# A change to a kernel

A Trainium2 kernel in Tile. Each change is traced through the code before it is run; then its result is given, and at the end why.

## The inputs

The reference program's inputs, by name, type and shape:

~~~text
x: float32 [3750, 256]
src: int32 [60000]
dst: int32 [60000]
edge_type_8: int32 [60000]
L0_gnn_conv_weights: float32 [8, 4, 256, 64]
L0_gnn_attn_l: float32 [8, 4, 64]
L0_gnn_attn_r: float32 [8, 4, 64]
L0_gnn_h_bias: float32 [256]
L0_ffn_attention_mask: float32 [8, 1, 1, 512]
L0_ffn_wr: float32 [256, 1]
L0_ffn_br: float32 [1]
L0_ffn_w1: float32 [256, 1024]
L0_ffn_b1: float32 [1024]
L0_ffn_w2: float32 [1024, 256]
L0_ffn_b2: float32 [256]
L1_gnn_W: float32 [256, 256]
L1_gnn_att_src: float32 [4, 64]
L1_gnn_att_dst: float32 [4, 64]
L1_gnn_bias: float32 [256]
L1_ffn_Wr: float32 [256, 8]
L1_ffn_br: float32 [8]
L1_ffn_W1: float32 [8, 256, 512]
L1_ffn_b1: float32 [8, 512]
L1_ffn_W2: float32 [8, 512, 256]
L1_ffn_b2: float32 [8, 256]
L1_ffn_gamma: float32 [256]
L1_ffn_beta: float32 [256]
L2_gnn_Wq: float32 [256, 256]
L2_gnn_bq: float32 [256]
L2_gnn_Wk: float32 [256, 256]
L2_gnn_bk: float32 [256]
L2_gnn_Wv: float32 [256, 256]
L2_gnn_bv: float32 [256]
L2_gnn_Wskip: float32 [256, 256]
L2_gnn_bskip: float32 [256]
L2_gnn_gamma: float32 [256]
L2_gnn_beta: float32 [256]
L2_ffn_gate_w: float32 [256, 8]
L2_ffn_gate_b: float32 [8]
L2_ffn_w1: float32 [8, 256, 1024]
L2_ffn_b1: float32 [8, 1024]
L2_ffn_w2: float32 [8, 1024, 256]
L2_ffn_b2: float32 [8, 256]
L3_gnn_W1: float32 [256, 256]
L3_gnn_b1: float32 [256]
L3_gnn_W2: float32 [256, 256]
L3_gnn_b2: float32 [256]
L3_gnn_a: float32 [1]
L3_ffn_gate_w: float32 [256, 16]
L3_ffn_gate_b: float32 [16]
L3_ffn_w1: float32 [16, 256, 512]
L3_ffn_b1: float32 [16, 512]
L3_ffn_w2: float32 [16, 512, 256]
L3_ffn_b2: float32 [16, 256]
L3_ffn_gamma: float32 [256]
L3_ffn_beta: float32 [256]
~~~

## The kernel

This version passes the check below. Parts that the changes do not touch are left out, as marked.

~~~python
# ... lines 1 to 3 stand in the diff
import concourse.bass as bass
import concourse.tile as tile
from concourse import mybir
from concourse.bass import ds
from concourse.masks import make_identity
F32 = mybir.dt.float32
BF16 = mybir.dt.bfloat16
I32 = mybir.dt.int32
U32 = mybir.dt.uint32
AF = mybir.ActivationFunctionType
ALU = mybir.AluOpType
AX = mybir.AxisListType
ET = mybir.EngineType
PSUM = bass.MemoryType.PSUM
DRAM = bass.MemoryType.DRAM
P = 128
N = 3750
NT = 30
NLAST = N - (NT - 1) * P
NP = NT * P
D = 256
E = 60000
EP, EC = 125, 480
NCH = 560
NB, BP = 5, 112
GC = 7
RB = 112
TD = 17
NV = TD + 1
SPLIT = 5
JS = 5
NQ = NV + SPLIT + JS
NCB = NQ * NT
CAPS = (90, 38, 30, 25, 23, 21, 19, 18, 17, 16, 15, 15, 14, 14, 13, 13, 12,
        12, 12, 11, 11, 11, 11, 10, 10, 10, 10, 10, 10, 3)
TILE_OF = [t for t, n in enumerate(CAPS) for _ in range(n)]
# ... lines 40 to 43 left out
HS = NT // 2
BIG = 1.0e30
TINY = 1.0e-37
PAD_KEY = 4096
PAD_LOC = 1024.0
def flat(ap, pat="p a b -> p (a b)"):
    return ap.rearrange(pat)
class Gnn:
    AHEAD = 2
    def __init__(self, tc, ins, out):
        self.tc, self.nc, self.ins, self.out = tc, tc.nc, ins, out
# ... lines 55 to 60 left out
    def pools(self, stack, **spec):
        got = []
        for name, bufs in spec.items():
            if bufs < 0:
                got.append(stack.enter_context(self.tc.tile_pool(name=name, bufs=-bufs, space=PSUM)))
            else:
                got.append(stack.enter_context(self.tc.tile_pool(name=name, bufs=bufs)))
        return got
    def regs(self, row, engine, max_val):
        _, vals = self.nc.values_load_multi_w_load_instructions(
            row, engines=[engine], min_val=0, max_val=max_val,
            skip_runtime_bounds_check_because="bounded by how the row is built on chip")
        return vals
    def load_w(self, pool, w, name):
        t = pool.tile([P, w.shape[0] // P, w.shape[1]], F32, name=name)
        self.nc.sync.dma_start(t, w.rearrange("(c p) n -> p c n", p=P))
        return t
    def load_row(self, pool, v, name, parts=P):
        t = pool.tile([parts, v.shape[0]], F32, name=name)
        self.nc.sync.dma_start(t, v.partition_broadcast(parts))
        return t
    def ln_stats(self, pool, src, name):
        nc = self.nc
        mv = pool.tile([P, NT, 2], F32, name=name + "_mv")
        rstd = pool.tile([P, NT], F32, name=name + "_rstd")
        st = pool.tile([P, NT, 6], F32, name=name + "_st")
# ... lines 87 to 92 left out
    def row_stats(self, mv, st, src, t):
        self.nc.vector.bn_stats(st, src[:, t, :])
        self.nc.vector.bn_aggr(mv[:, t, :], st)
# ... lines 96 to 98 left out
    def x_stats(self):
        mv = self.kept([P, NT, 2], F32, "x_mv")
        rstd = self.kept([P, NT], F32, "x_rstd")
        return mv, rstd
    def normed(self, out, src, stats, t):
        mv, rstd = stats
        self.nc.vector.tensor_scalar(out, src[:, t, :], mv[:, t, 0:1], rstd[:, t:t + 1],
                                     op0=ALU.subtract, op1=ALU.mult)
    def transposed(self, out, src, pp):
        ps = pp.tile([P, 2, P], F32, name="xT_ps")
# ... lines 109 to 119 left out
    def scatter(self, table, idx, src, group):
        inst = self.nc.gpsimd.indirect_dma_start(
            out=table, out_offset=bass.IndirectOffsetOnAxis(ap=idx, axis=0), in_=src, in_offset=None)
        self.tc.declare_no_dep(inst.ins, group=group, reason="scatters to different rows")
        self.tc.add_to_no_dep_group(group, inst.ins)
# ... lines 125 to 130 left out
        self.dram = stack.enter_context(self.tc.tile_pool(name="dram", bufs=1, space=DRAM))
        c = self.const
        self.ident = c.tile([P, P], F32, name="ident")
        make_identity(nc, self.ident)
        self.iota = c.tile([P, P], F32, name="iota")
        nc.gpsimd.iota(self.iota, pattern=[[1, P]], base=0, channel_multiplier=0,
                       allow_small_or_imprecise_dtypes=True)
        self.iota_p = c.tile([P, 1], F32, name="iota_p")
        nc.gpsimd.iota(self.iota_p, pattern=[[0, 1]], base=0, channel_multiplier=1,
                       allow_small_or_imprecise_dtypes=True)
        self.eps = c.tile([P, 1], F32, name="eps")
# ... lines 142 to 144 left out
        self.before = c.tile([P, P], F32, name="before")
        nc.vector.tensor_scalar(self.before, self.iota, self.iota_p, None, op0=ALU.is_gt)
        self.after = c.tile([P, P], F32, name="after")
        nc.vector.tensor_scalar(self.after, self.iota, self.iota_p, None, op0=ALU.is_lt)
# ... lines 149 to 163 left out
        ps = pp.tile([P, 2, P], F32, name="bin_ps")
# ... lines 165 to 176 left out
        end = pool.tile([parts, nb], F32, name="bin_end")
# ... lines 178 to 187 left out
        nc.gpsimd.iota(ids, pattern=[[1, n]], base=0, channel_multiplier=0,
                       allow_small_or_imprecise_dtypes=True)
        acc = pool.tile([1, n], F32, name="ct_acc")
# ... lines 191 to 193 left out
        nc.vector.tensor_scalar(out, acc, float(top), None, op0=ALU.min)
    def counting_sort(self, keep, rec, key_op, nb, tab, name, pad_rec=None):
        nc = self.nc
        row = keep.tile([EP, EC], I32, name=name + "_row")
# ... lines 198 to 230 left out
                slot = pool.tile([EP, EC], I32, name="slot")
                nc.vector.tensor_copy(slot, pos)
                hi = pool.tile([EP, EC], I32, name="hi")
# ... lines 234 to 236 left out
        group = self.new_group()
# ... lines 238 to 242 left out
        lo = pool.tile(list(key.shape), I32, name=name + "_lo")
        nc.vector.tensor_scalar(lo, key, 127, None, op0=ALU.bitwise_and)
        hi = pool.tile(list(key.shape), I32, name=name + "_hi")
        nc.vector.tensor_scalar(hi, key, 12, None, op0=ALU.arith_shift_right)
        nc.vector.scalar_tensor_tensor(out, hi, PAD_LOC, lo, op0=ALU.mult, op1=ALU.add)
# ... lines 248 to 281 left out
    def block_places(self, tab):
        nc = self.nc
        self.put_dram = self.dram.tile([EP, 2, EC], I32, name="put_dram")
        with ExitStack() as st:
# ... lines 286 to 292 left out
            T, S = new("T"), new("S")
# ... lines 294 to 386 left out
        nc.gpsimd.iota(ids, pattern=[[bp, nb]], base=0, channel_multiplier=1,
                       allow_small_or_imprecise_dtypes=True)
        ge = pool.tile([bp, nb, NT], F32, name=nm + "ge")
# ... lines 390 to 400 left out
        first, last = got
        nc.vector.scalar_tensor_tensor(first, ids, float(P), first, op0=ALU.mult, op1=ALU.add)
        nc.vector.tensor_scalar(first, first, float(E), None, op0=ALU.min)
# ... lines 404 to 406 left out
        at = pool.tile([bp, nb], I32, name=nm + "first2")
        nc.vector.tensor_scalar(at, first, 2.0, None, op0=ALU.mult)
# ... lines 409 to 420 left out
        nc.vector.tensor_scalar(kT, kT, float(PAD_KEY), None, op0=ALU.add)
# ... lines 422 to 436 left out
                junk = work.tile([EP, EC], F32, name="junk")
# ... lines 438 to 465 left out
            g0 = pool.tile([P, NCH], I32, name="g0")
# ... lines 467 to 471 left out
            self.g0_dram = self.dram.tile([P, NCH], I32, name="g0_dram")
# ... lines 473 to 517 left out
    def segments(self, pool, pp, kT, dT):
        nc = self.nc
        S = 3 * P + 1
# ... lines 521 to 532 left out
        last = self.dram.tile([NCH + 1], F32, name="key_last")
# ... lines 534 to 547 left out
        for H in (4, 8):
            B = RB // H
# ... lines 550 to 571 left out
    def dst_onehot(self, pool, c0):
        nc = self.nc
        rows = pool.tile([P, GC * P], BF16, name="rows")
        nc.sync.dma_start(rows, self.dl_dram[c0 * P:(c0 + GC) * P].partition_broadcast(P))
        t = pool.tile([P, GC * P], F32, name="ohT")
        nc.vector.tensor_scalar(t, rows, self.iota_p, None, op0=ALU.is_equal)
        return t
    def heads(self, pool, H):
        nc, B = self.nc, RB // H
# ... lines 581 to 589 left out
        same = pool.tile([RB, RB], F32, name="hd_same")
        nc.vector.tensor_scalar(same, hr, hc, None, op0=ALU.is_equal)
# ... lines 592 to 596 left out
    def attention(self, acc, table, idx, row, W, H, select, logits, with_max=False):
        nc = self.nc
        B, DH = RB // H, D // H
        C = 2 * B + 1
        S = 3 * P + 1
# ... lines 602 to 614 left out
                        gt = gp.tile([P, GC, wide], F32, name="gt")
# ... lines 616 to 621 left out
                    seg = sp.tile([RB, S], F32, name="seg_b")
                    ends = sp.tile([RB, 2 * C + 2], F32, name="ends_b")
# ... lines 624 to 669 left out
                    less = sp.tile([RB, H], F32, name="less")
# ... lines 671 to 674 left out
                    fac = sp.tile([P, H], F32, name="fac")
# ... lines 676 to 683 left out
        nc, DH = self.nc, D // H
        for i, gt in enumerate(gts):
# ... lines 686 to 706 left out
    def sum_to_nodes(self, acc, table, idx, loc, ct, width, finish, G=5, bufs=3):
# ... lines 708 to 715 left out
                    gt = gp.tile([P, G, width], F32, name="gt")
# ... lines 717 to 729 left out
        nc, ins = self.nc, self.ins
        R, H, DH = 8, 4, 64
        RH = R * H
# ... lines 733 to 752 left out
                xn = xp.tile([P, D], F32, name="xn")
                self.normed(xn, self.x, stats, t)
                xT = xp.tile([P, 2, P], F32, name="xT")
# ... lines 756 to 772 left out
        nc, R, H = self.nc, 8, 4
        self.feat = self.dram.tile([NP * R, D + H], F32, name="l0_feat")
        self.er_dram = self.dram.tile([P, NT * R * H], F32, name="l0_er_dram")
        with ExitStack() as st:
            pool, = self.pools(st, l0er=1)
            er = pool.tile([P, NT, R * H], F32, name="l0_er")
            def beside():
                self.over = self.edges.tile([EP, 1], F32, name="over")
                self.chunks_by_dst(tab, CAPS)
                self.block_places(tab)
# ... lines 783 to 785 left out
        nc, ins = self.nc, self.ins
        R, H, DH = 8, 4, 64
        RH = R * H
        feat = self.feat
# ... lines 790 to 794 left out
                er = tp.tile([P, NT, RH], F32, name="l0_er")
                nc.sync.dma_start(flat(er), self.er_dram)
                g0 = tp.tile([P, NCH], I32, name="g0")
# ... lines 798 to 803 left out
                def select(c, tiles):
                    ohT = self.dst_onehot(ohp, c)
                    ps = pp.tile([P, GC, RH], F32, name="er_ps")
                    for j in range(GC):
                        nc.tensor.matmul(ps[:, j, :], ohT[:, j * P:(j + 1) * P],
                                         flat(er[:, ds(tiles[j], 1), :]), start=True, stop=True)
                    return c, ps
                def logits(out, gt, sel):
                    c, ps = sel
                    s = wp.tile([P, GC, R, H], F32, name="sel")
                    nc.vector.tensor_tensor(s, ps.rearrange("p g (r h) -> p g r h", r=R),
                                            toh[:, c:c + GC].unsqueeze(3).to_broadcast([P, GC, R, H]), ALU.mult)
                    l = wp.tile([P, GC, H], F32, name="l")
                    nc.vector.tensor_reduce(l, s.rearrange("p g r h -> p g h r"), AX.X, ALU.add)
                    nc.vector.tensor_tensor(l, l, gt[:, :, D:D + H], ALU.add)
                    nc.vector.scalar_tensor_tensor(out, l, 0.2, l, op0=ALU.mult, op1=ALU.max)
# ... lines 820 to 973 left out
                    def select(c, tiles):
                        ohT = self.dst_onehot(ohp, c)
                        ps = pp.tile([P, GC, H], F32, name="ad_ps")
                        for j in range(GC):
                            nc.tensor.matmul(ps[:, j, :], ohT[:, j * P:(j + 1) * P],
                                             node[:, ds(tiles[j], 1), :H].rearrange("p a h -> p (a h)"),
                                             start=True, stop=True)
                        return ps
                    def logits(out, gt, ps):
                        l = wp.tile([P, GC, H], F32, name="l")
                        nc.vector.tensor_tensor(l, ps, gt[:, :, D:D + H], ALU.add)
                        nc.vector.scalar_tensor_tensor(out, l, 0.2, l, op0=ALU.mult, op1=ALU.max)
# ... lines 986 to 1015 left out
    def l1_ffn(self):
        nc, ins = self.nc, self.ins
        X, F, T = 8, 512, 3
# ... lines 1019 to 1158 left out
                    def select(c, tiles):
                        ohT = self.dst_onehot(ohp, c)
                        ps = pp.tile([P, GC + 1, D], F32, name="q_ps")
                        for j in range(GC):
                            nc.tensor.matmul(ps[:, j, :], ohT[:, j * P:(j + 1) * P],
                                             flat(q[:, ds(tiles[j], 1), :]), start=True, stop=True)
                        return ps
                    def logits(out, gt, ps):
                        k = gt[:, :, D:]
                        nc.vector.tensor_tensor(k, k, ps[:, :GC], ALU.mult)
                        nc.vector.tensor_reduce(out, k.rearrange("p g (h d) -> p g h d", h=H), AX.X, ALU.add)
# ... lines 1170 to 1327 left out
    def l2_ffn(self, entry):
        nc, ins = self.nc, self.ins
        X, F = 8, 1024
# ... lines 1331 to 1333 left out
        ROWS = CCH * P
        with ExitStack() as st:
# ... lines 1336 to 1363 left out
            with ExitStack() as st2:
                ep, xp, pp, tp = self.pools(st2, f2e=2, f2w=2, f2p=-2, f2tp=-2)
                half = ROWS // 2
                for x in range(X):
                    w1 = self.load_w(ep, ins["L2_ffn_w1"][x], "f2_w1")
                    w2 = self.load_w(ep, ins["L2_ffn_w2"][x], "f2_w2")
                    b1 = ep.tile([P, FC], F32, name="f2_b1")
                    nc.sync.dma_start(b1, ins["L2_ffn_b1"][x].rearrange("(c p) -> p c", p=P))
                    b2 = self.load_row(ep, ins["L2_ffn_b2"][x], "f2_b2")
                    xT = xp.tile([P, 2, ROWS], F32, name="xT")
# ... lines 1374 to 1377 left out
                    hT = xp.tile([P, FC, ROWS], F32, name="hT")
                    for f in range(FC):
                        for q in range(2):
# ... lines 1381 to 1384 left out
                            nc.scalar.activation(hT[:, f, q * half:(q + 1) * half], ps, AF.Relu,
                                                 bias=b1[:, f:f + 1], scale=1.0)
                    for c in range(CCH):
# ... lines 1388 to 1390 left out
                        nc.vector.tensor_tensor(y, ps, b2, ALU.add)
                        r0 = x * ROWS + c * P
                        nc.sync.dma_start(ytab[r0:r0 + P], y)
            with ExitStack() as st2:
                cp, wp = self.pools(st2, f2c=1, f2o=2)
                G, FMAX = 5, 3.4028234663852886e38
                fill = {}
                for v in (0.0, 1e4, -1e4):
                    fill[v] = cp.tile([P, G, D], F32, name=f"fill{len(fill)}")
                    nc.vector.memset(fill[v], v)
                for t0 in range(0, NT, G):
                    y = wp.tile([P, G, D], F32, name="yg")
                    for j in range(G):
                        self.gather(y[:, j, :], ytab, back[:, t0 + j:t0 + j + 1])
                    nc.vector.tensor_tensor(y, y, wt[:, t0:t0 + G].unsqueeze(2).to_broadcast([P, G, D]), ALU.mult)
                    bad = wp.tile([P, G, D], F32, name="bad", bufs=3)
                    nc.vector.tensor_tensor(bad, y, y, ALU.not_equal)
                    nc.vector.copy_predicated(y, bad.bitcast(I32), fill[0.0])
                    for op, lim, v in ((ALU.is_gt, FMAX, 1e4), (ALU.is_lt, -FMAX, -1e4)):
                        bad = wp.tile([P, G, D], F32, name="bad", bufs=3)
# ... lines 1411 to 1416 stand in the diff
        with ExitStack() as outer:
            keep, = self.pools(outer, l3=1)
            self.load_by_src(keep)
            stats = self.ln_stats(keep, self.x, "l3")
            a = self.load_row(keep, ins["L3_gnn_a"], "l3_a")
            inv = {}
            W = D + 1
            acc = keep.tile([P, NT + 1, W], F32, name="l3_accu")
            def ones(gt, c0, g):
                nc.scalar.copy(gt[:, :, D], self.ones[:, :g])
            def inverse(name):
                r = keep.tile([P, NT], F32, name="l3_" + name)
                has = keep.tile([P, NT], F32, name="l3_has" + name)
                nc.vector.tensor_scalar(has, acc[:, :NT, D], 0.0, None, op0=ALU.is_gt)
                nc.vector.tensor_scalar(r, acc[:, :NT, D], 1.0, None, op0=ALU.max)
                nc.vector.reciprocal(r, r)
# ... lines 1433 to 1482 left out
    def l3_ffn(self, entry):
        nc, ins = self.nc, self.ins
        X, F, K = 16, 512, 2
# ... lines 1486 to 1488 left out
        with ExitStack() as st:
# ... lines 1490 to 1589 left out
            T = 3
            wp, pp = self.pools(st, f3o=3, f3op=-3)
            for t0 in range(0, NT, T):
                y = wp.tile([P, T, D], F32, name="f3_yall")
                nc.sync.dma_start(y, xtab[t0 * P:(t0 + T) * P].rearrange("(t p) d -> p t d", p=P))
                mv, rstd = wp.tile([P, T, 2], F32, name="f3_ymv"), wp.tile([P, T], F32, name="f3_yr")
                for t in range(t0, t0 + T):
# ... lines 1597 to 1607 left out
                    bn = wp.tile([P, 6], F32, name="bn")
                    self.row_stats(mv, bn, y, t - t0)
                self.inverse_std(rstd, mv)
                for t in range(t0, t0 + T):
                    row, x = y[:, t - t0, :], self.x[:, t, :]
                    nc.vector.scalar_tensor_tensor(row, row, mv[:, t - t0, 0:1], gamma, op0=ALU.subtract, op1=ALU.mult)
                    nc.vector.scalar_tensor_tensor(x, row, rstd[:, t - t0:t - t0 + 1], x, op0=ALU.mult, op1=ALU.add)
                self.store(t0, t0 + T)
class Regular(Gnn):
    AHEAD = 3
    behind = None
    def dst_onehot(self, pool, c0):
        nc = self.nc
        rows = pool.tile([P, GC * P], BF16, name="rows")
        nc.sync.dma_start(rows, self.dl_dram[c0 * P:(c0 + GC) * P].partition_broadcast(P))
        t = pool.tile([P, GC * P], F32, name="ohT", bufs=2)
        nc.scalar.activation(t, rows, AF.Abs, bias=self.iota_p, scale=-1.0)
        nc.scalar.activation(t, t, AF.Relu, bias=self.ones[:, 0:1], scale=-1.0)
        return t
    def onehot(self, wp, c):
        nc = self.nc
        oh = wp.tile([P, GC, P], F32, name="oh")
        for j in range(GC):
            nc.scalar.activation(oh[:, j, :], self.iota, AF.Abs, bias=self.dloc[:, c + j:c + j + 1],
# ... lines 1632 to 1647 stand in the diff
            st.enter_context(self.tc.manual_schedule(engines={ET.DVE, ET.PE, ET.Activation, ET.Pool}))
            gts, sel, weights, batch = {}, {}, {}, {}
            def joins(k):
                return k > 0 and TILE_OF[k] == TILE_OF[k - 1]
            def starts(k):
                return k == len(TILE_OF) or k % B == 0 or not joins(k)
            def fetch(g):
                gts[g] = gp.tile([P, GC, wide], F32, name="gt")
                for j in range(GC):
                    k = g * GC + j
                    self.gather(gts[g][:, j, :row], table, idx[:, k:k + 1])
            def choose(g):
                sel[g] = select(g * GC, TILE_OF[g * GC:(g + 1) * GC])
            def make_logits(g):
                if g % NG == 0:
                    c0 = g * GC
# ... lines 1664 to 1666 left out
                    seg = sp.tile([RB, S], F32, name="seg_b")
# ... lines 1668 to 1692 left out
            def softmax_2(batch):
# ... lines 1694 to 1709 left out
                if joins(batch["c0"]):
                    al = sp.tile([RB, 1], F32, name="al")
                    nc.vector.scalar_tensor_tensor(al, xs[:, B:B + 1], mc[:, 0:1], ends[:, 2 * C:2 * C + 1],
                                                   op0=ALU.subtract, op1=ALU.mult)
                    nc.scalar.activation(al, al, AF.Exp)
                prev = sp.tile([RB, 1], F32, name="prev")
                nc.vector.tensor_copy(prev, mc[:, P - 1:])
                m = None
                if with_max:
                    nc.tensor.transpose(m_ps, mc, self.ident[:RB, :RB])
                    m = wp.tile([P, B, H], F32, name="m")
                    nc.vector.tensor_tensor(m, m_ps.rearrange("p (h b) -> p b h", h=H),
                                            self.is_last[:, batch["c0"]:batch["c0"] + B].unsqueeze(2)
                                            .to_broadcast([P, B, H]), ALU.mult)
                weights[batch["c0"] // B] = dict(w=w, m=m, al=al, ends=ends, bank=bank)
            def scale_rows(g):
                s, j0, gt = weights[g // NG], g % NG * GC, gts[g]
                wj = s["w"][:, j0:j0 + GC, :]
                rows = gt[:, :, :D].rearrange("p g (h d) -> p g h d", h=H)
                nc.vector.tensor_tensor(rows, rows, wj.unsqueeze(3).to_broadcast([P, GC, H, DH]), ALU.mult)
                nc.scalar.copy(gt[:, :, D:D + H], wj)
# ... lines 1731 to 1737 stand in the diff
                for j in range(GC):
                    k = g * GC + j
                    if starts(k):
                        if len(ready) == SUMS:
                            add()
# ... lines 1743 to 1749 stand in the diff
                nc.vector.tensor_scalar(at, self.iota[:RB], ends[:, 2 * C + 1:], None, op0=ALU.is_equal)
                less = sp.tile([RB, H], F32, name="less")
                nc.vector.scalar_tensor_tensor(less, sh, s["al"], sh, op0=ALU.mult, op1=ALU.subtract)
# ... lines 1753 to 1768 stand in the diff
                if g + 1 < ALL:
                    fetch(g + 1)
                new = g % NG == 0 and NG <= g < ALL + NG
# ... lines 1772 to 1774 left out
                if g < ALL:
                    make_logits(g)
                if g + 1 < ALL:
# ... lines 1778 to 1783 stand in the diff
                    k = g - NG
                    oh = self.onehot(wp, k * GC)
                    s = weights[k // NG]
                    first = k % NG == 0 and joins(k * GC)
                    if first:
                        f_ps = factor(s)
                    scale_rows(k)
                    while ready:
                        add()
                    if first:
# ... lines 1794 to 1799 stand in the diff
        nc = self.nc
        self.blocks = self.dram.tile([P * NCB, 1], I32, name="blocks")
        with ExitStack() as st:
            with ExitStack() as st2:
                wp, = self.pools(st2, none=1)
                none = wp.tile([P, NCB], I32, name="none")
                nc.gpsimd.memset(none, P)
# ... lines 1807 to 1830 stand in the diff
        got = pool.tile([P, K], I32, name="db_got")
        nc.sync.dma_start(got, self.blocks.rearrange("(p k) a -> p (k a)", p=P)[:, :K])
        part = pool.tile([P, K], I32, name="db_part")
        loc = [pool.tile([P, K], BF16, name=f"db_loc{i}") for i in range(2)]
        nc.vector.tensor_scalar(part, got, 255, None, op0=ALU.bitwise_and)
        nc.vector.tensor_copy(loc[0], part)
        nc.vector.tensor_scalar(part, got, 8, None, op0=ALU.arith_shift_right)
        nc.vector.tensor_scalar(part, part, 127, None, op0=ALU.bitwise_and)
# ... lines 1839 to 1844 stand in the diff
                ohs = []
                for q in sets:
                    k = q * NT + h * HS
                    pair = []
                    for i in range(2):
                        oh = wp.tile([P, P, HS], BF16, name=f"db_oh{i}")
                        nc.vector.tensor_tensor(oh, ids, loc[i][:, k:k + HS].unsqueeze(1)
# ... lines 1852 to 1869 stand in the diff
        with ExitStack() as outer:
            keep, sp, gp, wp, xp, pp, tp, ep = self.pools(outer, l3=1, l3s=4, l3g=5, l3w=2, l3x=2, l3p=-2, l3tp=-1,
                                                          l3ep=-2)
            stats = self.ln_stats(keep, self.x, "l3")
            a = self.load_row(keep, ins["L3_gnn_a"], "l3_a")
            w = [self.load_w(keep, ins[f"L3_gnn_W{i}"], f"l3_W{i}") for i in (1, 2)]
            bias = [self.load_row(keep, ins[f"L3_gnn_b{i}"], f"l3_b{i}") for i in (1, 2)]
            idx = dict(x=self.srci[:, SP0:], m=keep.tile([P, JS * NT], I32, name="l3_idxm"))
            loc = dict(x=self.dloc[:, SP0:], m=keep.tile([P, JS * NT], F32, name="l3_locm"))
            with ExitStack() as st:
                pool, = self.pools(st, l3i=1)
                got = pool.tile([P, JS * NT], I32, name="l3_got")
                nc.scalar.dma_start(got, self.blocks.rearrange("(p k) a -> p (k a)", p=P)[:, NCB - JS * NT:])
                part = pool.tile([P, JS * NT], I32, name="l3_part")
                nc.vector.tensor_scalar(part, got, 255, None, op0=ALU.bitwise_and)
                nc.vector.tensor_copy(loc["m"], part)
                nc.vector.tensor_scalar(part, got, 8, None, op0=ALU.arith_shift_right)
                nc.vector.tensor_scalar(idx["m"], part, -float(TD * P), 0.0, op0=ALU.add, op1=ALU.max)
            two, third = {}, {}
            for n, k in (("x", NT), ("m", TD)):
                two[n] = keep.tile([P, k, 2, D], BF16, name="l3_two" + n)
                third[n] = keep.tile([P, k, D + 2], BF16, name="l3_third" + n)
                nc.vector.memset(third[n][:, :, D:], 1.0)
            def split(n, t, v):
                hm, lo = two[n][:, t], third[n][:, t, :D]
# ... lines 1895 to 1899 left out
            def sums(n, blocks, table, cols):
                rows = []
                for c in range(0, len(cols), G):
                    some = cols[c:c + G]
                    gt = gp.tile([P, G, D + 1], F32, name="gt")
# ... lines 1905 to 1983 left out
            def last(t, v):
                nc.vector.tensor_tensor(v, v, bias[1], ALU.add)
                xn = xp.tile([P, D], F32, name="xn")
                self.normed(xn, self.x, stats, t)
                nc.vector.tensor_tensor(v, v, xn, ALU.add)
                prelu(v)
                nc.vector.tensor_tensor(self.x[:, t, :], self.x[:, t, :], v, ALU.add)
                self.enter(entry, t, xp, ep)
# ... lines 1992 to 2029 left out
~~~

## The check

Each version is built for the chip and then run in the instruction-level simulator with its race detector on. The run must end, and the outputs must be finite and agree with the reference within bounds. A version can fail by a data race, a semaphore race, a deadlock, NaN or inf, wrong values, a read of memory that it has not written, or a refusal by the build. The simulator fills memory that was never written with NaN and refuses most reads of bytes that still belong to an earlier tile. Tile gives a tile its slot at its first write; tiles of one tag take their slots in the order in which the code first writes them, while other ready work may be reordered; a deadlock over slots is found when the kernel is built.

## Change 1, to the kernel above

~~~diff
--- before.py
+++ after.py
@@ -1,3 +1,4 @@
+import itertools
 from contextlib import ExitStack
 import numpy as np
 import concourse.bacc as bacc
@@ -1411,6 +1412,9 @@
                         nc.vector.tensor_scalar(bad, y, lim, None, op0=op)
                         nc.vector.copy_predicated(y, bad.bitcast(I32), fill[v])
                     nc.vector.tensor_tensor(self.x[:, t0:t0 + G, :], self.x[:, t0:t0 + G, :], y, ALU.add)
+                    self.beside_l2_sums()
+    def beside_l2_sums(self):
+        pass
     def l3_gnn(self, entry):
         nc, ins = self.nc, self.ins
         xtab, mtab = (self.dram.tile([NP, D], F32, name="l3_" + n) for n in ("xt", "m"))
@@ -1632,16 +1636,18 @@
                                  scale=-1.0)
         nc.scalar.activation(flat(oh), flat(oh), AF.Relu, bias=self.ones[:, 0:1], scale=-1.0)
         return oh
-    def attention(self, acc, table, idx, row, W, H, select, logits, with_max=False):
+    def attention(self, acc, table, idx, row, W, H, select, logits, with_max=False, bufs=None, sums_bufs=None,
+                  done=None, steps=lambda n: None):
         nc = self.nc
         B, DH = RB // H, D // H
         C = 2 * B + 1
         S = 3 * P + 1
         NG = B // GC
-        SUMS = 4 if H == 4 else 2
+        SUMS = sums_bufs or (4 if H == 4 else 2)
         wide = max(row, W)
         with ExitStack() as st:
-            cp, gp, wp, sp, pt, pg = self.pools(st, at=1, atg=9 if H == 4 else 5, atw=2, ats=2, atp=-2, atsum=-SUMS)
+            cp, gp, wp, sp, pt, pg = self.pools(st, at=1, atg=bufs or (9 if H == 4 else 5), atw=2, ats=2,
+                                                  atp=-2, atsum=-SUMS)
             same, sb, sh = self.heads(cp, H)
             prev = sp.tile([RB, 1], F32, name="prev")
             nc.vector.memset(prev, 0.0)
@@ -1731,7 +1737,7 @@
                 if s["m"] is not None:
                     nc.scalar.copy(gt[:, :, D + H:D + 2 * H], s["m"][:, j0:j0 + GC, :])
                     nc.scalar.copy(gt[:, :, D + 2 * H], self.is_last[:, g * GC:(g + 1) * GC])
-            open_, ready = None, []
+            open_, ready, ring = None, [], None
             def sums(g, oh):
                 nonlocal open_
                 gt = gts.pop(g)
@@ -1743,7 +1749,7 @@
                         open_ = k, pg.tile([P, W], F32, name="sum_ps")
                     nc.tensor.matmul(open_[1], oh[:, j, :], gt[:, j, :W], start=starts(k), stop=starts(k + 1))
                     if starts(k + 1):
-                        ready.append(open_)
+                        ready.append((*open_, k + 1))
             def factor(s):
                 ends, f_ps = s["ends"], s["bank"][:, 2 * P - H:2 * P]
                 at = sp.tile([RB, P], F32, name="at_row")
@@ -1753,16 +1759,24 @@
                 nc.tensor.matmul(f_ps, at, less, start=True, stop=True)
                 return f_ps
             def add():
-                k, ps = ready.pop(0)
+                nonlocal ring
+                k, ps, end = ready.pop(0)
                 t = TILE_OF[k]
-                if not joins(k):
-                    nc.scalar.copy(acc[:, t, :], ps)
-                    return
-                fac = weights[k // B]["fac"]
-                for lo, n in ((0, D), (D, H)):
-                    a = acc[:, t, lo:lo + n].rearrange("p (h d) -> p h d", h=H)
-                    nc.vector.tensor_tensor(a, a, fac.unsqueeze(2).to_broadcast([P, H, n // H]), ALU.mult)
-                nc.vector.tensor_tensor(acc[:, t, :], acc[:, t, :], ps, ALU.add)
+                last = end == len(TILE_OF) or not joins(end)
+                if joins(k):
+                    out = acc[:, t, :] if done is None else ring
+                    fac = weights[k // B]["fac"]
+                    for lo, n in ((0, D), (D, H)):
+                        a = out[:, lo:lo + n].rearrange("p (h d) -> p h d", h=H)
+                        nc.vector.tensor_tensor(a, a, fac.unsqueeze(2).to_broadcast([P, H, n // H]), ALU.mult)
+                    nc.vector.tensor_tensor(out, out, ps, ALU.add)
+                elif done is None or not last:
+                    out = ring = acc[:, t, :] if done is None else wp.tile([P, W], F32, name="ring")
+                    nc.scalar.copy(out, ps)
+                else:
+                    out = ps
+                if done is not None and last:
+                    done(t, out)
             fetch(0)
             choose(0)
             for g in range(-(-ALL // NG) * NG + NG + 1):
@@ -1778,6 +1792,7 @@
                     choose(g + 1)
                 elif g + 1 == ALL and self.behind is not None:
                     self.behind()
+                steps(0)
                 if new:
                     softmax_2(full)
                 if NG <= g < ALL + NG:
@@ -1794,6 +1809,7 @@
                         s["fac"] = fac = sp.tile([P, H], F32, name="fac")
                         nc.vector.tensor_scalar(fac, f_ps, 1.0, None, op0=ALU.add)
                     sums(k, oh)
+                steps(1)
                 while g >= ALL + NG and ready:
                     add()
     def l01(self):
@@ -1807,24 +1823,209 @@
                 nc.sync.dma_start(self.blocks.rearrange("(p k) a -> p (k a)", p=P), none)
             pool, = self.pools(st, put=1)
             group = self.new_group()
-            def beside(gnn, c0, c1):
-                put = pool.tile([EP, 2, c1 - c0], I32, name=f"put{c0}")
-                self.behind = lambda: nc.vector.memset(put, 0)
-                gnn()
-                nc.gpsimd.dma_start(put, self.put_dram[:, :, c0:c1])
-                for c in range(c1 - c0):
-                    self.scatter(self.blocks, put[:, 0, c:c + 1], put[:, 1, c:c + 1], group)
-            beside(self.l0_gnn, 0, 320)
-            self.l0_ffn()
-            beside(self.l1_gnn, 320, EC)
+            def put(c0, c1):
+                rows = pool.tile([EP, 2, 320], I32, name="put")[:, :, :c1 - c0]
+                self.behind = lambda: nc.vector.memset(rows, 0)
+                def issue():
+                    nc.gpsimd.dma_start(rows, self.put_dram[:, :, c0:c1])
+                    for c in range(c1 - c0):
+                        self.scatter(self.blocks, rows[:, 0, c:c + 1], rows[:, 1, c:c + 1], group)
+                return issue
+            self.l0(put(0, 320))
+            issue = put(320, EC)
+            self.l1_gnn()
+            issue()
             self.l1_ffn()
             self.behind = None
+    def l0(self, behind):
+        nc, ins = self.nc, self.ins
+        R, H, DH = 8, 4, 64
+        RH = R * H
+        KEEP, T, FC = N // 2 - 1, 2, 8
+        HALF = NT * P // 2
+        ydram = self.dram.tile([NP, D], F32, name="f0_y")
+        with ExitStack() as st:
+            fp, = self.pools(st, f0=1)
+            row = fp.tile([P, NP], F32, name="f0_row")
+            col = fp.tile([P, NT], F32, name="f0_col")
+            rank = fp.tile([P, NT, 4], F32, name="f0_rank")
+            nc.vector.memset(rank, 0.0)
+            less = fp.tile([P, NT], F32, name="f0_less")
+            nc.vector.memset(less, 0.0)
+            junk = fp.tile([P, P], F32, name="f0_junk")
+            ge = fp.tile([P, HALF], BF16, name="f0_ge")
+            one = fp.tile([P, 1], BF16, name="f0_one")
+            nc.vector.memset(one, 1.0)
+            mv, rstd = fp.tile([P, NT, 2], F32, name="f0_mv"), fp.tile([P, NT], F32, name="f0_rstd")
+            xmv, _ = self.x_stats()
+            wp, hp, pp = self.pools(st, f0w=2, f0h=1, f0p=-1)
+            hbank, ybank, ebank = (pp.tile([P, 512], F32, name=n) for n in ("f0_hb", "f0_yb", "f0_eb"))
+            with ExitStack() as st2:
+                tp, ap, ohp = self.pools(st2, l0t=1, l0a=2, l0oh=self.AHEAD)
+                er = tp.tile([P, NT, RH], F32, name="l0_er")
+                nc.sync.dma_start(flat(er), self.er_dram)
+                g0 = tp.tile([P, NCH], I32, name="g0")
+                nc.sync.dma_start(g0, self.g0_dram)
+                w1 = self.load_w(fp, ins["L0_ffn_w1"], "f0_w1")
+                w2 = self.load_w(fp, ins["L0_ffn_w2"], "f0_w2")
+                b1 = fp.tile([P, FC], F32, name="f0_b1")
+                nc.sync.dma_start(b1, ins["L0_ffn_b1"].rearrange("(c p) -> p c", p=P))
+                b2 = self.load_row(fp, ins["L0_ffn_b2"], "f0_b2")
+                wr = self.load_w(fp, ins["L0_ffn_wr"], "f0_wr")
+                br = self.load_row(fp, ins["L0_ffn_br"], "f0_br")
+                hb = self.load_row(fp, ins["L0_gnn_h_bias"], "l0_hb")
+                wrb = fp.tile([P, 2, P], F32, name="f0_wrb")
+                nc.vector.tensor_copy(wrb, wr.to_broadcast([P, 2, P]))
+                toh = tp.tile([P, NCH, R], BF16, name="toh")
+                with ExitStack() as st3:
+                    typ = self.pools(st3, l0ty=1)[0].tile([P, NCH], I32, name="typ")
+                    nc.vector.tensor_scalar(typ, g0, 7, None, op0=ALU.bitwise_and)
+                    nc.vector.tensor_tensor(toh, typ.unsqueeze(2).to_broadcast([P, NCH, R]),
+                                            self.iota[:, :R].unsqueeze(1).to_broadcast([P, NCH, R]), ALU.is_equal)
+                def select(c, tiles):
+                    ohT = self.dst_onehot(ohp, c)
+                    ps = ebank[:, c // GC % 2 * 256:][:, :GC * RH].rearrange("p (g r) -> p g r", g=GC)
+                    for j in range(GC):
+                        nc.tensor.matmul(ps[:, j, :], ohT[:, j * P:(j + 1) * P], flat(er[:, ds(tiles[j], 1), :]),
+                                         start=True, stop=True)
+                    return c, ps
+                def logits(out, gt, sel):
+                    c, ps = sel
+                    s = ap.tile([P, GC, R, H], F32, name="sel")
+                    nc.vector.tensor_tensor(s, ps.rearrange("p g (r h) -> p g r h", r=R),
+                                            toh[:, c:c + GC].unsqueeze(3).to_broadcast([P, GC, R, H]), ALU.mult)
+                    l = ap.tile([P, GC, H], F32, name="l")
+                    nc.vector.tensor_reduce(l, s.rearrange("p g r h -> p g h r"), AX.X, ALU.add)
+                    nc.vector.tensor_tensor(l, l, gt[:, :, D:D + H], ALU.add)
+                    nc.vector.scalar_tensor_tensor(out, l, 0.2, l, op0=ALU.mult, op1=ALU.max)
+                nodes, ranks, products = [], [], []
+                every = itertools.cycle((False, False, False, True))
+                def done(t, sums):
+                    rd = wp.tile([P, H], F32, name="rd")
+                    nc.vector.tensor_scalar(rd, sums[:, D:], TINY, None, op0=ALU.max)
+                    nc.vector.reciprocal(rd, rd)
+                    y = wp.tile([P, D], F32, name="fin", bufs=1)
+                    nc.vector.tensor_tensor(y.rearrange("p (h d) -> p h d", h=H),
+                                            sums[:, :D].rearrange("p (h d) -> p h d", h=H),
+                                            rd.unsqueeze(2).to_broadcast([P, H, DH]), ALU.mult)
+                    x = self.x[:, t, :]
+                    nc.vector.tensor_tensor(x, x, hb, ALU.add)
+                    nc.vector.tensor_tensor(x, x, y, ALU.add)
+                    bn = wp.tile([P, 6], F32, name="bn")
+                    self.row_stats(mv, bn, self.x, t)
+                    if t % T == T - 1:
+                        two = slice(t + 1 - T, t + 1)
+                        nc.scalar.activation(rstd[:, two], mv[:, two, 1], AF.Sqrt, bias=self.eps, scale=1.0)
+                        nodes.append((norm, t + 1 - T))
+                def norm(t0):
+                    nc.vector.reciprocal(rstd[:, t0:t0 + T], rstd[:, t0:t0 + T])
+                    xT = wp.tile([P, 2, T * P], F32, name="xT")
+                    then = []
+                    for i in range(T):
+                        xn = wp.tile([P, D], F32, name="xn")
+                        self.normed(xn, self.x, (mv, rstd), t0 + i)
+                        nc.vector.tensor_tensor(self.x[:, t0 + i, :], self.x[:, t0 + i, :], xn, ALU.add)
+                        then.append((turn, t0 + i, xn, xT))
+                    nodes[:0] = then + [(weigh, t0 + i, xT) for i in range(T)]
+                def turn(t, xn, xT):
+                    ps = ybank[:, D:].rearrange("p (c n) -> p c n", c=2)
+                    for c in range(2):
+                        nc.tensor.transpose(ps[:, c, :], xn[:, c * P:(c + 1) * P], self.ident)
+                    nc.scalar.copy(xT[:, :, t % T * P:(t % T + 1) * P], ps)
+                    if t % T == T - 1:
+                        hT = hp.tile([P, FC, T * P], F32, name="hT")
+                        products.extend((hidden, xT, hT, f) for f in range(FC))
+                        products.extend((outer, t + 1 - T + i, hT, c) for i in range(T) for c in range(2))
+                def weigh(t, xT):
+                    ps, own = ybank[:, D:D + P], row[:, t * P:(t + 1) * P]
+                    for c in range(2):
+                        nc.tensor.matmul(ps, wrb[:, c, :], xT[:, c, t % T * P:(t % T + 1) * P],
+                                         start=(c == 0), stop=(c == 1))
+                    nc.vector.tensor_scalar(own, ps, br, None, op0=ALU.add)
+                    if t == NT - 1:
+                        nc.vector.memset(row[:, N:], -3.0e38)
+                    ranks.append((compare, t))
+                def compare(t):
+                    own, w = row[:, t * P:(t + 1) * P], col[:, t:t + 1]
+                    nc.vector.tensor_tensor(junk, own, self.ident, ALU.mult)
+                    nc.vector.tensor_reduce(w, junk, AX.X, ALU.add)
+                    nc.vector.tensor_scalar(junk, own, w, None, op0=ALU.is_gt, op1=ALU.add,
+                                            accum_out=rank[:, t, 0:1])
+                    nc.vector.scalar_tensor_tensor(junk, own, w, self.after, op0=ALU.is_equal, op1=ALU.mult,
+                                                   accum_out=rank[:, t, 1:2])
+                    for i, lo in enumerate(range(0, t * P, HALF)):
+                        hi = min(lo + HALF, t * P)
+                        nc.vector.tensor_scalar(ge[:, :hi - lo], row[:, lo:hi], w, None, op0=ALU.is_ge,
+                                                op1=ALU.add, accum_out=rank[:, t, 2 + i:3 + i])
+                        a, b = lo // P, hi // P
+                        ps = ebank[:, 2 * GC * RH + 32:2 * GC * RH + 32 + b - a]
+                        for u in range(a, b):
+                            nc.tensor.matmul(ps[:, u - a:u - a + 1], ge[:, (u - a) * P:(u - a + 1) * P], one,
+                                             start=True, stop=True)
+                        nc.vector.tensor_tensor(less[:, a:b], less[:, a:b], ps, ALU.add)
+                def hidden(xT, hT, f):
+                    ps = hbank[:, f % 2 * T * P:(f % 2 + 1) * T * P]
+                    for c in range(2):
+                        nc.tensor.matmul(ps, w1[:, c, f * P:(f + 1) * P], xT[:, c, :], start=(c == 0), stop=(c == 1))
+                    nc.scalar.activation(hT[:, f, :], ps, AF.Gelu_apprx_tanh, bias=b1[:, f:f + 1], scale=1.0)
+                def outer(t, hT, c):
+                    ps = ybank[:, :D]
+                    for f in range(c * FC // 2, (c + 1) * FC // 2):
+                        nc.tensor.matmul(ps, hT[:, f, t % T * P:(t % T + 1) * P], w2[:, f, :],
+                                         start=(f == 0), stop=(f == FC - 1))
+                    if c:
+                        y = wp.tile([P, D], F32, name="y")
+                        nc.vector.tensor_tensor(y, ps, b2, ALU.add)
+                        nc.sync.dma_start(ydram[t * P:(t + 1) * P], y)
+                def do(queue):
+                    f, *args = queue.pop(0)
+                    f(*args)
+                def steps(n):
+                    if nodes:
+                        do(nodes)
+                    if next(every) and ranks:
+                        do(ranks)
+                    for _ in range(1 + n):
+                        if products:
+                            do(products)
+                self.attention(None, self.feat, g0, D + H, D + H, H, select, logits, bufs=8, sums_bufs=3,
+                               done=done, steps=steps)
+            behind()
+            while nodes or ranks or products:
+                for queue in (nodes, ranks):
+                    if queue:
+                        do(queue)
+                for _ in range(2):
+                    if products:
+                        do(products)
+            r = fp.tile([P, NT], F32, name="f0_r")
+            nc.vector.tensor_reduce(r, rank, AX.X, ALU.add)
+            later = fp.tile([P, NT], F32, name="f0_later")
+            nc.vector.tensor_scalar(later, self.iota[:, :NT], -float(P), float(P * (NT - 1)), op0=ALU.mult, op1=ALU.add)
+            nc.vector.tensor_tensor(later, later, less, ALU.subtract)
+            nc.vector.tensor_tensor(r, r, later, ALU.add)
+            wm = fp.tile([P, NT], F32, name="f0_wm")
+            nc.vector.scalar_tensor_tensor(wm, r, float(KEEP), col, op0=ALU.is_lt, op1=ALU.mult)
+            G = 3
+            gp, = self.pools(st, f0g=3)
+            for t0 in range(0, NT, G):
+                y = gp.tile([P, G, D], F32, name="f0_got")
+                nc.sync.dma_start(y, ydram[t0 * P:(t0 + G) * P].rearrange("(t p) d -> p t d", p=P))
+                for t in range(t0, t0 + G):
+                    nc.vector.scalar_tensor_tensor(self.x[:, t, :], y[:, t - t0, :], wm[:, t:t + 1], self.x[:, t, :],
+                                                   op0=ALU.mult, op1=ALU.add)
+                    bn = wp.tile([P, 6], F32, name="bn")
+                    self.row_stats(xmv, bn, self.x, t)
     def l2_ffn(self, entry):
         with ExitStack() as st:
-            pools = self.pools(st, dbk=1, dbw=2, dbp=-1)
+            self.work = self.dense_blocks(*self.pools(st, dbk=1, dbw=2, dbo=3, dbp=-1))
             super().l2_ffn(entry)
-            self.dense_blocks(*pools)
-    def dense_blocks(self, pool, wp, pp):
+            for _ in self.work:
+                pass
+    def beside_l2_sums(self):
+        for _ in range(2 * NV // (NT // 5)):
+            next(self.work, None)
+    def dense_blocks(self, pool, wp, op, pp):
         nc = self.nc
         self.adT, self.ad = (self.dram.tile([NV, P, NT * P], BF16, name=n) for n in ("adT", "ad"))
         K = (NV + SPLIT) * NT
@@ -1839,6 +2040,21 @@
         nc.vector.tensor_copy(loc[1], part)
         ids = pool.tile([P, P, HS], BF16, name="db_ids")
         nc.vector.tensor_copy(ids, self.iota.unsqueeze(2).to_broadcast([P, P, HS]))
+        ident = pool.tile([P, P], BF16, name="db_ident")
+        nc.vector.tensor_copy(ident, self.ident)
+        def half(out, name, products):
+            row = op.tile([P, HS, P], BF16, name="db_row" + name)
+            for b in range(0, HS, 4):
+                n = min(4, HS - b)
+                ps = pp.tile([P, 4, P], F32, name="db_ps" + name)
+                for j in range(n):
+                    some = products(b + j)
+                    for i, (lhsT, rhs) in enumerate(some):
+                        nc.tensor.matmul(ps[:, j, :], lhsT, rhs, start=(i == 0), stop=(i == len(some) - 1))
+                nc.scalar.copy(row[:, b:b + n, :], ps[:, :n, :])
+            nc.sync.dma_start(out, flat(row))
+            return row
+        last = None
         for v in range(NV):
             sets = (2 * v, 2 * v + 1) if v < SPLIT else (v + SPLIT,)
             for h in range(2):
@@ -1852,18 +2068,13 @@
                                                 .to_broadcast([P, P, HS]), ALU.is_equal)
                         pair.append(oh)
                     ohs.append(pair)
-                for i, (out, name) in enumerate(((self.adT, "T"), (self.ad, ""))):
-                    row = wp.tile([P, HS, P], BF16, name="db_row" + name)
-                    for b in range(0, HS, 4):
-                        n = min(4, HS - b)
-                        ps = pp.tile([P, 4, P], F32, name="db_ps" + name)
-                        for j in range(n):
-                            for q, pair in enumerate(ohs):
-                                nc.tensor.matmul(ps[:, j, :], pair[i][:, :, b + j], pair[1 - i][:, :, b + j],
-                                                 start=(q == 0), stop=(q == len(ohs) - 1))
-                        copy = nc.vector.tensor_copy if i else nc.scalar.copy
-                        copy(row[:, b:b + n, :], ps[:, :n, :])
-                    nc.sync.dma_start(out[v, :, h * HS * P:(h + 1) * HS * P], flat(row))
+                at = slice(h * HS * P, (h + 1) * HS * P)
+                row = half(self.adT[v, :, at], "T", lambda b: [(pair[0][:, :, b], pair[1][:, :, b]) for pair in ohs])
+                if last is not None:
+                    last()
+                last = lambda row=row, v=v, at=at: half(self.ad[v, :, at], "", lambda b: [(row[:, b, :], ident)])
+                yield
+        last()
     def l3_gnn(self, entry):
         nc, ins = self.nc, self.ins
         G = 5
~~~

### Trace

1. Hunks in order.
- `import itertools`.
- `beside_l2_sums` hook after each group of 5 tiles in `l2_ffn`.
- `attention` gains `bufs`, `sums_bufs`, `done`, `steps`; sizes of `atg` and `atsum`.
- `ready` entries carry `end`; `add` uses `acc`, a new tag `ring`, or `sum_ps` directly, then calls `done`.
- `steps(0)` and `steps(1)` on every trip g.
- `put` becomes one tag of width 320.
- New `l0`: tags `xT` (pool `f0w=2`), `hT` (`f0h=1`), PSUM tiles `hbank`, `ybank`, `ebank`, queues `nodes`, `ranks`, `products`.
- `dense_blocks` becomes a generator; `ad` is made as `row` times `ident`.

2. Constants. H=4, B=28, NG=4. CAPS adds to 524, not NCH=560; NCH sizes the tables and the loop follows `TILE_OF`. `ALL` and lines 40 to 43 are left out. 524 chunks need at least 75 groups, so `NG <= g < ALL + NG` holds through g=78.

3. PSUM. `f0p` takes 3 banks and `atsum` 3, which leaves 2 for `atp=-2`; the tags of that pool are left out. In `ebank`, `select` uses columns 0..224 and 256..480, and `compare` uses 480..495 (at most 15 tiles per `HALF`=1920). All are inside 512, and each matmul there has start and stop. The SBUF total cannot be formed.

4. First writes and operands. `rank` and `less` are memset. `col[:, t]` is written in `compare` before its use. `compare(t)` reads `row[:, :t*P]`, written by earlier `weigh` calls. `ring` is written by `nc.scalar.copy(out, ps)` in the first batch of a tile before a joining batch scales it. Each VectorE operation in `done` has one PSUM input. `ge` and `one` are both bf16. These close.

5. When does `done` fire? A tile whose last chunk lies in group k is summed at g=k+4. It is added at g=k+5 by `while ready: add()`, between `steps(0)` (s0) and `steps(1)` (s1). `ready` is empty on entry to `sums` and cannot reach 3 in seven chunks on these tiles. Odd tiles:
- tile 1: chunk 127, g23; tile 3: 182, g31; tile 5: 226, g37
- tile 7: 263, g42; tile 9: 296, g47; tile 11: 326, g51
- tile 13: 354, g55; tile 15: 380, g59; tile 17: 404, g62
- tile 19: 427, g66; tile 21: 449, g69; tile 23: 470, g72
- tile 25: 490, g75; tile 27: 510, g77

6. Queue rates. A pair gives 5 nodes (norm, 2 turns, 2 weighs), one per `steps` call. It gives 12 products (8 `hidden`, 4 `outer`), one at s0 and two at s1, so four trips per pair. Pair 0: norm g23 s1, turns g24, hidden g24 s1 to g26 s1, outer(0,0) g27 s0, outer(0,1) and outer(1,0) g27 s1, outer(1,1) g28 s0. From tile 17 on, pairs arrive every 2 to 4 trips, so products fall behind. Hidden work starts at s1 of g60 (pair 14), g64 (16), g68 (18), g72 (20), g76 (22), g80 (24).

7. Is the `outer` group in `ybank[:, :D]` disturbed? It opens with `start=(f == 0)` at c=0 and continues at c=1 in a later call. `turn` and `weigh` write `ybank[:, D:]`, the same 2 KiB bank.
- g63 s1: turn 17, outer(14,1), outer(15,0).
- g64 s0: weigh 16 with `start=(c == 0)`, then outer(15,1).

The Trainium skill, page PSUM — Partial Sum Buffer, states that a first matmul clears the written-bits of the whole bank on the quadrants it writes, and that a later matmul without the flag then overwrites. So f=4 of tile 15 overwrites the sum of f=0..3. On a chip that gives finite wrong values in `ydram`.

8. Does `hT` with one slot block? `products` is first-in first-out, so the first `hidden` of a pair follows the last `outer` of the pair before. The slot is free in program order.

9. Does `xT` with two slots block? Pair p+4 takes the slot of pair p at `nc.scalar.copy(xT[...], ps)` in its first `turn`. That needs all eight `hidden` matmul pairs of pair p.
- turn 20 at g70 s0: pair 16 finished at g66.
- turn 22 at g73 s0: pair 18 finished at g70.
- turn 24 at g76 s0: pair 20 finished at g74.
- Pair 24 holds the node queue through weigh 25 at g77 s1, so norm 26 is at g78 s0 and turn 26 at g78 s1.
- Pair 22 runs f=0,1 at g76 s1, f=2..4 at g77, f=5 at g78 s0, and f=6,7 at g78 s1, after `do(nodes)`.

The copy of turn 26 is therefore written before two readers of the slot it needs; pair 24 still holds the other slot.

10. Can those readers pass it? The loop stands under `manual_schedule(engines={ET.DVE, ET.PE, ET.Activation, ET.Pool})`, read here as written order on those engines. The PSUM page of the Trainium skill also gives the ScalarE queue as strict FIFO and matmuls as completing in program order.
- ScalarE order: copy of turn 26, Gelu f=6, Gelu f=7.
- TensorE order: transposes of turn 26, matmuls f=6, matmuls f=7.

The f=6 matmuls can run. The f=7 matmuls write `hbank[:, 256:512]` while Gelu f=6 reads `hbank[:, 0:256]`. That is one tile in one bank, and Tile serializes such a pair of engines. The cycle: the copy needs the release of pair 22's `xT`; the release needs the f=7 matmuls; those need Gelu f=6; Gelu f=6 stands behind the copy. No printed line breaks it.

11. `put`. The second tile shares the single slot and is first written by the memset in `self.behind` during `l1_gnn`. The first tile's scatters are issued by `behind()` in `l0`, earlier in the code, so the slot comes free.

12. `dense_blocks`. Six hooks of 2·18//6 = 6 steps cover the 36 yields, and the closing loop runs `last()`. The tag `db_rowT` has 3 slots with 2 live. `row[:, b, :]` as the stationary operand against `ident` yields its transpose, which is `ad`; the small counts survive bf16. PSUM adds two tags of one bank, as before. Nothing fails here.

13. Weighing. Two faults are traced. The slot cycle on `xT` at g78 s1 is found when the kernel is built, so it comes before any value. The cleared accumulation in `ybank` (step 7) can show only once the build has passed. The cycle rests on written order under `manual_schedule` and on the chunk positions from CAPS. If ScalarE work could be reordered there, the build would pass and step 7 would decide. An SBUF refusal cannot be excluded, since the total was not formed. The forecast is a deadlock reported at build.

Verdict before the run: it deadlocks (chance of passing: 4 in 100).

### Result

The version deadlocked.

~~~text
DeadlockException: Deadlock detected!
Tile f0_got_77899 (needed by I-77900, InstDMACopy from kernel.py::2013) is waiting for a slot of tag 'f0_got' (without tag= or offset=, a tile's tag is its name) of pool 'f0g' (bufs=3); all of that tag's slots are held by f0_got_77857, f0_got_77871, f0_got_77885.
Tile xT_76386 (needed by I-76417, InstTensorCopy from kernel.py::1934) is waiting for a slot of tag 'xT' (without tag= or offset=, a tile's tag is its name) of pool 'f0w' (bufs=2); all of that tag's slots are held by xT_75972, xT_76178.
Tile seg_b_79082 (needed by I-79084, InstDMACopy from kernel.py::1676) is waiting for a slot of tag 'seg_b' (without tag= or offset=, a tile's tag is its name) of pool 'ats' (bufs=2); all of that tag's slots are held by seg_b_78637, seg_b_78812.
Tile ends_b_79083 (needed by I-79085, InstDMACopy from kernel.py::1677) is waiting for a slot of tag 'ends_b' (without tag= or offset=, a tile's tag is its name) of pool 'ats' (bufs=2); all of that tag's slots are held by ends_b_78638, ends_b_78813.
Tile seg_b_87006 (needed by I-87008, InstDMACopy from kernel.py::1676) is waiting for a slot of tag 'seg_b' (without tag= or offset=, a tile's tag is its name) of pool 'ats' (bufs=2); all of that tag's slots are held by seg_b_86748, seg_b_86853.
Tile ends_b_87007 (needed by I-87009, InstDMACopy from kernel.py::1677) is waiting for a slot of tag 'ends_b' (without tag= or offset=, a tile's tag is its name) of pool 'ats' (bufs=2); all of that tag's slots are held by ends_b_86749, ends_b_86854.
If the tiles on a line above must be live at the same time, raise bufs= for their tag or give some of them another tag.
  line 2223, in kernel: with tile.TileContext(nc) as tc, ExitStack() as stack:
~~~

## Trying a fix

Steps 9 and 10 found it: `xT_76386` waits on tag `xT` of `f0w` (bufs=2), held by `xT_75972` and `xT_76178`, whose late `hidden` readers stand behind the copy. The node queue needs a brake on backlog. Step 7's `outer` group in `ybank` must be closed too.

~~~diff
--- before.py
+++ after.py
@@ -1936,5 +1936,5 @@
                         hT = hp.tile([P, FC, T * P], F32, name="hT")
                         products.extend((hidden, xT, hT, f) for f in range(FC))
-                        products.extend((outer, t + 1 - T + i, hT, c) for i in range(T) for c in range(2))
+                        products.extend((outer, t + 1 - T + i, hT) for i in range(T))
                 def weigh(t, xT):
                     ps, own = ybank[:, D:D + P], row[:, t * P:(t + 1) * P]
@@ -1969,14 +1969,15 @@
                         nc.tensor.matmul(ps, w1[:, c, f * P:(f + 1) * P], xT[:, c, :], start=(c == 0), stop=(c == 1))
                     nc.scalar.activation(hT[:, f, :], ps, AF.Gelu_apprx_tanh, bias=b1[:, f:f + 1], scale=1.0)
-                def outer(t, hT, c):
+                def outer(t, hT):
                     ps = ybank[:, :D]
-                    for f in range(c * FC // 2, (c + 1) * FC // 2):
+                    for f in range(FC):
                         nc.tensor.matmul(ps, hT[:, f, t % T * P:(t % T + 1) * P], w2[:, f, :],
                                          start=(f == 0), stop=(f == FC - 1))
-                    if c:
-                        y = wp.tile([P, D], F32, name="y")
-                        nc.vector.tensor_tensor(y, ps, b2, ALU.add)
-                        nc.sync.dma_start(ydram[t * P:(t + 1) * P], y)
+                    y = wp.tile([P, D], F32, name="y")
+                    nc.vector.tensor_tensor(y, ps, b2, ALU.add)
+                    nc.sync.dma_start(ydram[t * P:(t + 1) * P], y)
                 def do(queue):
+                    if queue is nodes and len(products) > FC + 2 * T:
+                        return
                     f, *args = queue.pop(0)
                     f(*args)
~~~

A pair now queues 10 products. One unissued `hidden` of the pair two back leaves at least 1 + 2 + 10 = 13, so the limit of 12 keeps the new `xT` copy behind every reader, in the drain loop too. Products are popped regardless, so both loops end. Each `outer` group closes before `turn` or `weigh` starts another in `ybank`. No space is added. The risk left is a fault in the other hunks that the build stop hid, or a total not printed. Chance of passing: 72 in 100.

The patched version passed the check.

The pass shows that the two edits together close the slot cycle and that the space total fits; it does not show which edit was needed, since neither was run alone, and nothing was run on a chip. The try's sentence that the node queue needs a brake goes too far for these tiles. With ten products to a pair and no brake, step 6's count starts pair 22's `hidden` calls at s0 of g74 and ends them at s1 of g76, before turn 26 at s1 of g78. The joined `outer` therefore already removes the traced cycle, and the brake makes the order hold whatever the rates. The patch cures the fault for the check. It gives up the two-step split of `outer`, and its brake can also hold `weigh` and `norm`, where holding a pair's first `turn` would do.

## Why change 1 failed

The rule comes from the check and the code: a tile gets its slot at its first write, and `manual_schedule` keeps the written order on each engine it names, so no reader of a tile may depend, through engine order or data, on the first write of the tile that takes its slot. Here the f=7 matmuls did, through Gelu f=6. Before the change this loop held no `turn` or `hidden`: `l01` called `self.l0_ffn()` after `self.l0_gnn`, outside the loop.

On a chip. The build stops while the instructions are being ordered, so no program exists and nothing reaches a chip.

The trace in hindsight. Steps 9 and 10 decided it, by the right cause. Step 4 is false in "Each VectorE operation in `done` has one PSUM input": only the two that read `sums` can have one, and none when `sums` is `ring`. Step 5 is false for tiles 28 and 29 if `ALL` is 75: their last chunks lie in group 74, and at g=79 only the last `while` adds them, after `steps(1)`. Neither changes the forecast.

Step 2 rested on the left-out `ALL`, step 3 on the left-out tags of `atp`, and step 10 on a reading of `manual_schedule`. The deadlock settles step 13's doubt: the build did not reorder its way past the copy. Step 7's cleared accumulation was never run by itself: the first run stopped at build, and the patched version closes each group in one call.

To carry over. Where a change interleaves work from queues that drain at different rates under `manual_schedule`, run the queues by hand to the last trips. Check each reader that is written after the first write of the tile that takes its slot: it deadlocks if it stands behind that write, on its own engine or through another. Writing every read and write of the old tile before that first write is enough to be safe from this cycle, but a reader that can run ahead on another engine does no harm.
